# A change to a kernel

A Trainium2 kernel in Tile for eight cores. Each change is traced through the code before it is run; then its result is given, and at the end why.

## The inputs

From the reference program:

~~~python
kernel_name = 'mk_perceiver_d1_seqx_r2_d1a2cd'
~~~

The reference program's inputs, by name, type and shape, before any split over the cores:

~~~text
x: bfloat16 [8, 128, 512]
ctx_1024: bfloat16 [8, 2048, 512]
L0_xattn_Wq: bfloat16 [512, 512]
L0_xattn_Wk: bfloat16 [512, 512]
L0_xattn_Wv: bfloat16 [512, 512]
L0_xattn_Wo: bfloat16 [512, 512]
L0_attn_key: bfloat16 [1024, 2, 512]
L0_attn_value: bfloat16 [1024, 2, 512]
L0_attn_in_w: bfloat16 [1536, 512]
L0_attn_in_b: bfloat16 [1536]
L0_attn_out_w: bfloat16 [512, 512]
L0_attn_out_b: bfloat16 [512]
L0_ffn_router_w: bfloat16 [8, 512]
L0_ffn_w1: bfloat16 [8, 512, 2048]
L0_ffn_w2: bfloat16 [8, 2048, 512]
~~~

## The kernel

This version passes the check below.

~~~python
from concourse import mybir
import concourse.bass as bass
from concourse.masks import make_identity
from concourse.kernels.custom_comms.mesh import (
    tile_mesh_allgather_device,
    tile_mesh_einops_device,
)
G8 = [list(range(8))]
BF = mybir.dt.bfloat16
F32 = mybir.dt.float32
F16 = mybir.dt.float16
I32 = mybir.dt.int32
U32 = mybir.dt.uint32
AF = mybir.ActivationFunctionType
OP = mybir.AluOpType
AX = mybir.AxisListType
CORES = ("core_a", "core_b", "hbm")
RND = 1536.0
EPS = 1e-5
CAP = 321
ISQ = 1.0 / (32.0 ** 0.5)
SLOTS = [(0, 128), (128, 128), (256, 65)]
def input_shard_spec():
    return {
        "x": (CORES, None, None),
        "ctx_1024": (CORES, None, None),
        "L0_ffn_w1": (CORES, None, None),
        "L0_ffn_w2": (CORES, None, None),
    }
PIECES = [(0, 256), (256, 256)]
def layer_norm(nc, sb, x, out, cst, tag, parts=1):
    w = 512 // parts
    st = sb.tile([128, parts, 6], F32, name="ln_st_" + tag)
    mv = sb.tile([128, 2], F32, name="ln_mv_" + tag)
    lv = sb.tile([128, 1], F32, name="ln_lv_" + tag)
    rs = sb.tile([128, 1], F32, name="ln_rs_" + tag)
    for i in range(parts):
        nc.vector.bn_stats(st[:, i, :], x[:, i * w : (i + 1) * w])
    nc.vector.bn_aggr(mv[:], st[:])
    nc.scalar.activation(lv[:], mv[:, 1:2], AF.Ln, bias=cst["eps"][:])
    nc.scalar.activation(rs[:], lv[:], AF.Exp, scale=-0.5)
    nc.vector.tensor_scalar(out=out, in0=x, scalar1=mv[:, 0:1], scalar2=rs[:], op0=OP.subtract, op1=OP.mult)
def all_max(tc, sb, ps, m, cols, cst, tag, warm=None):
    nc = tc.nc
    n, k = m.shape[1], len(cols)
    ag = sb.tile([128, 8, n], F32, name="gm_ag_" + tag)
    tile_mesh_allgather_device(tc, ag[:], m[:], "R p f -> S p R f", replica_groups=G8)
    mr = sb.tile([128, k], F32, name="gm_mr_" + tag)
    dg = sb.tile([128, k, 128], F32, name="gm_dg_" + tag)
    pb = ps.tile([128, k, 128], F32, name="gm_pb_" + tag, tag="tiny", bufs=1)
    for i, (a, b) in enumerate(cols):
        nc.vector.tensor_reduce(out=mr[:, i : i + 1], in_=ag[:, :, a:b], op=OP.max, axis=AX.XY)
    for i in range(k):
        nc.vector.tensor_scalar(out=dg[:, i, :], in0=cst["identf"][:], scalar1=mr[:, i : i + 1], scalar2=None, op0=OP.mult)
        nc.tensor.matmul(pb[:, i, :], lhsT=cst["ones128"][:], rhs=dg[:, i, :], start=True, stop=True)
    return pb
def keep_warm(nc, ps_tile, cst, n):
    for _ in range(n):
        nc.tensor.matmul(ps_tile, lhsT=cst["warm"][:, 0:128], rhs=cst["warm"][:, 0:128], start=True, stop=True, skip_group_check=True)
def constants(nc, cp):
    c = {}
    nc.scalar.preload_act_table_set("natural_log_exp_and_others")
    c["eps"] = cp.tile([128, 1], F32, name="eps")
    nc.vector.memset(c["eps"][:], EPS)
    c["rnd"] = cp.tile([128, 1], F32, name="rnd")
    nc.vector.memset(c["rnd"][:], RND)
    c["warm"] = cp.tile([128, 512], BF, name="warm")
    nc.vector.memset(c["warm"][:], 0.0)
    c["identf"] = cp.tile([128, 128], F32, name="identf")
    make_identity(nc, c["identf"][:])
    c["ident"] = cp.tile([128, 128], BF, name="ident")
    nc.vector.tensor_copy(c["ident"][:], c["identf"][:])
    c["ones128"] = cp.tile([128, 128], F32, name="ones128")
    nc.gpsimd.memset(c["ones128"][:], 1.0)
    c["ones1"] = cp.tile([1, 128], BF, name="ones1")
    nc.vector.memset(c["ones1"][:], 1.0)
    c["ones32"] = cp.tile([128, 32], BF, name="ones32")
    nc.vector.memset(c["ones32"][:], 1.0)
    c["one8"] = cp.tile([128, 8], F32, name="one8")
    nc.vector.memset(c["one8"][:], 1.0)
    mi = cp.tile([128, 128], I32, name="mask_i")
    nc.gpsimd.iota(mi[:], pattern=[[-1, 128]], base=128, channel_multiplier=1)
    nc.vector.tensor_single_scalar(out=mi[:], in_=mi[:], scalar=3, op=OP.bitwise_and)
    mf = cp.tile([128, 128], F32, name="mask_f")
    nc.vector.tensor_copy(mf[:], mi[:])
    c["mk"] = cp.tile([128, 128], BF, name="mk")
    c["mq"] = cp.tile([128, 128], BF, name="mq")
    nc.vector.memset(c["mk"][:], 0.0)
    nc.vector.memset(c["mq"][:], 0.0)
    nc.vector.tensor_scalar(out=c["mk"][0:4, :], in0=mf[0:4, :], scalar1=0.0, scalar2=None, op0=OP.is_equal)
    nc.vector.tensor_scalar(out=c["mq"][0:4, :], in0=mf[0:4, :], scalar1=0.0, scalar2=1e30, op0=OP.is_equal, op1=OP.mult)
    nc.vector.memset(c["mk"][32:33, :], 1.0)
    nc.vector.memset(c["mq"][32:33, :], -1e30)
    kr = cp.tile([128, 128], F32, name="keyrow")
    nc.gpsimd.iota(kr[:], pattern=[[4, 4], [16, 8], [1, 4]], base=0, channel_multiplier=0, allow_small_or_imprecise_dtypes=True)
    kd = cp.tile([128, 128], F32, name="keydiag")
    nc.vector.tensor_mul(kd[:], kr[:], c["identf"][:])
    kc = cp.tile([128, 1], F32, name="keycol")
    nc.vector.reduce_sum(kc[:], kd[:], axis=AX.X)
    c["before"] = cp.tile([128, 128], BF, name="before")
    nc.vector.tensor_scalar(out=c["before"][:], in0=kr[:], scalar1=kc[:], scalar2=None, op0=OP.is_gt)
    c["slot"] = cp.tile([128, CAP], BF, name="slotiota")
    nc.gpsimd.iota(c["slot"][:], pattern=[[1, CAP]], base=-160, channel_multiplier=0, allow_small_or_imprecise_dtypes=True)
    c["iota8"] = cp.tile([128, 8], F32, name="iota8")
    nc.gpsimd.iota(c["iota8"][:], pattern=[[1, 8]], base=0, channel_multiplier=0, allow_small_or_imprecise_dtypes=True)
    return c
def load_inputs(tc, ins, kp, sb, pid):
    nc = tc.nc
    t = {}
    def plain(name, shape, src, pool, eng=nc.sync):
        t[name] = pool.tile(shape, BF, name=name)
        eng.dma_start(out=t[name][:], in_=src)
    def trans(name, src, rows, parts, pool):
        t[name] = pool.tile([128, 4, rows], BF, name=name)
        n = rows // parts
        for i in range(parts):
            nc.sync.dma_start_transpose(out=t[name][:, :, i * n : (i + 1) * n], in_=src[i * n : (i + 1) * n, :])
    ctx = ins["ctx_1024"][0]
    plain("x", [128, 512], ins["x"][0], kp, nc.scalar)
    trans("ctxT0", ctx[0:256, :], 256, 1, sb)
    trans("WkT", ins["L0_xattn_Wk"][:, :], 512, 1, sb)
    trans("ctxT1", ctx[256:512, :], 256, 1, sb)
    trans("WvT", ins["L0_xattn_Wv"][:, :], 512, 1, sb)
    trans("WqT", ins["L0_xattn_Wq"][:, :], 512, 1, sb)
    for c in range(1, 4):
        trans("ctxT%d" % (2 * c), ctx[512 * c : 512 * c + 256, :], 256, 1, sb)
        trans("ctxT%d" % (2 * c + 1), ctx[512 * c + 256 : 512 * c + 512, :], 256, 1, sb)
    trans("WoT", ins["L0_xattn_Wo"][:, :], 512, 1, sb)
    plain("rw", [8, 512], ins["L0_ffn_router_w"][:, :], kp)
    plain("ib", [1, 1536], ins["L0_attn_in_b"][:].unsqueeze(0), kp)
    plain("ob", [1, 512], ins["L0_attn_out_b"][:].unsqueeze(0), kp)
    t["wn"] = sb.tile([128, 2, 512], BF, name="wn")
    in_w, out_w = ins["L0_attn_in_w"], ins["L0_attn_out_w"]
    nc.scalar.dma_start(out=t["wn"][:, 0, :], in_=in_w[bass.ds(pid * 128, 128), :])
    nc.scalar.dma_start(out=t["wn"][0:64, 1, :], in_=in_w[bass.ds(pid * 64 + 1024, 64), :])
    nc.scalar.dma_start(out=t["wn"][64:128, 1, :], in_=out_w[bass.ds(pid * 64, 64), :])
    plain("w1", [128, 4, 2048], ins["L0_ffn_w1"][0].rearrange("(k p) f -> p k f", p=128), kp)
    plain("w2", [128, 16, 512], ins["L0_ffn_w2"][0].rearrange("(k p) f -> p k f", p=128), kp)
    return t
def cross_attention(tc, t, kp, sb, ps, cst, x1):
    nc = tc.nc
    W = Weights(tc, t, kp, sb, ps, cst)
    PE = mybir.EngineType.PE
    KT = [sb.tile([128, 4, 256], BF, name="KT%d" % c) for c in range(8)]
    V = [sb.tile([128, 512], BF, name="V%d" % i) for i in range(16)]
    QT = sb.tile([128, 4, 128], BF, name="QT")
    O = ps.tile([128, 4, 128], F32, name="O")
    den = ps.tile([128, 512], F32, name="den")
    PT, A = {}, {}
    rwT = kp.tile([128, 4, 8], BF, name="rwT")
    xn = sb.tile([128, 512], BF, name="xn")
    layer_norm(nc, sb, t["x"][:], xn[:], cst, "a")
    def k_group(c, gs):
        p = ps.tile([128, 512], F32, name="pk", tag="pj", bufs=2)
        for i, g in enumerate(gs):
            for e in range(4):
                nc.tensor.matmul(p[:, i * 256 : (i + 1) * 256], lhsT=t["WkT"][:, e, g * 128 : (g + 1) * 128], rhs=t["ctxT%d" % c][:, e, :], start=(e == 0), stop=(e == 3))
        nc.vector.tensor_copy(KT[c][:, gs[0] : gs[-1] + 1, :], p[:].rearrange("p (g k) -> p g k", g=len(gs)))
    def v_group(i):
        p = ps.tile([128, 512], F32, name="pv", tag="pj", bufs=2)
        o = (i % 2) * 128
        for e in range(4):
            nc.tensor.matmul(p[:], lhsT=t["ctxT%d" % (i // 2)][:, e, o : o + 128], rhs=t["WvT"][:, e, :], start=(e == 0), stop=(e == 3))
        nc.vector.tensor_copy(V[i][:], p[:])
    def scores(i):
        S = ps.tile([128, 4, 512], F32, name="S")
        o = (i % 2) * 128
        for g in range(4):
            for j in range(4):
                r = slice(32 * j, 32 * j + 32)
                nc.tensor.matmul(S[:, j, g * 128 : (g + 1) * 128], lhsT=KT[i // 2][r, g, o : o + 128], rhs=QT[r, g, :], start=True, stop=True)
        P = sb.tile([128, 4, 512], BF, name="P", bufs=6)
        nc.scalar.activation(P[:], S[:], AF.Exp, scale=ISQ)
        PT[i] = P
        if i % 2 and i < 14:
            A[i // 2] = sb.tile([128, 4, 512], BF, name="A", bufs=3)
            nc.vector.tensor_tensor(out=A[i // 2][:], in0=PT[i - 1][:], in1=P[:], op=OP.add)
    def row_sum(src, first, last):
        for j in range(4):
            nc.tensor.matmul(den[32 * j : 32 * j + 32, :], lhsT=cst["ones32"][:], rhs=src[:, j, :], start=first, stop=last, skip_group_check=True)
    def av(i):
        P = PT[i]
        for g in range(4):
            for j in range(4):
                h = g * 4 + j
                nc.tensor.matmul(O[32 * j : 32 * j + 32, g, :], lhsT=V[i][:, 32 * h : 32 * h + 32], rhs=P[:, j, g * 128 : (g + 1) * 128],
                                 start=(i == 0 and g == 0), stop=(i == 15), skip_group_check=True)
        if i >= 14:
            row_sum(P, False, i == 15)
        elif i % 2:
            row_sum(A[i // 2], i == 1, False)
    with tc.manual_schedule(engines={PE}):
        wp = ps.tile([128, 512], F32, name="wp", tag="pj", bufs=2)
        for i in range(10):
            nc.tensor.matmul(wp[:], lhsT=cst["warm"][:, 0:128], rhs=cst["warm"][:], start=True, stop=True)
        k_group(0, (0, 1))
        k_group(0, (2, 3))
        pt = ps.tile([128, 4, 128], BF, name="pt_a", tag="pj", bufs=2)
        for e in range(4):
            nc.tensor.transpose(pt[:, e, :], xn[:, e * 128 : (e + 1) * 128], cst["ident"][:])
        xnT = sb.tile([128, 4, 128], BF, name="xnT")
        nc.vector.tensor_copy(xnT[:], pt[:])
        k_group(1, (0, 1))
        k_group(1, (2, 3))
        v_group(0)
        v_group(1)
        pq = ps.tile([128, 4, 128], F32, name="pq", tag="pj", bufs=2)
        for g in range(4):
            for e in range(4):
                nc.tensor.matmul(pq[:, g, :], lhsT=t["WqT"][:, e, g * 128 : (g + 1) * 128], rhs=xnT[:, e, :], start=(e == 0), stop=(e == 3))
        nc.vector.tensor_copy(QT[:], pq[:])
        v_group(2)
        work = [("k", c, gs) for c in range(2, 8) for gs in ((0, 1), (2, 3))]
        order = work[:2]
        for n, k in enumerate(work[2:] + [None] * 3):
            order += [("v", n + 3, None)] + ([k] if k else [])
        done, adone, vdone = 0, 0, 3
        for i in range(16):
            scores(i)
            want = (i + 1) * len(order) // 15 if i < 15 else len(order)
            while adone < min(i, vdone - (1 if i < 14 else 0)):
                av(adone)
                adone += 1
            while done < want:
                kind, n, gs = order[done]
                if kind == "k":
                    k_group(n, gs)
                else:
                    v_group(n)
                    vdone += 1
                done += 1
            if i == 8:
                W.max_exchange()
                prw = ps.tile([128, 4, 8], BF, name="prw", tag="pj", bufs=2)
                for e in range(4):
                    nc.tensor.transpose(prw[:, e, :], t["rw"][:, e * 128 : (e + 1) * 128], cst["ident"][0:8, 0:8])
                nc.vector.tensor_copy(rwT[:], prw[:])
            if i == 10:
                W.quantise()
                W.finish()
        while adone < 16:
            av(adone)
            adone += 1
        wp = ps.tile([128, 512], F32, name="wp", tag="pj", bufs=2)
        keep_warm(nc, wp[:, 0:128], cst, 30)
    lden = sb.tile([128, 512], F32, name="lden")
    rden = sb.tile([128, 512], F32, name="rden")
    nc.scalar.activation(lden[:], den[:], AF.Ln)
    nc.scalar.activation(rden[:], lden[:], AF.Exp, scale=-1.0)
    OT = sb.tile([128, 4, 128], BF, name="OT")
    nc.vector.tensor_tensor(out=OT[:], in0=O[:], in1=rden[:].rearrange("p (g q) -> p g q", g=4), op=OP.mult)
    po = ps.tile([128, 512], F32, name="po", tag="pj", bufs=2)
    for g in range(4):
        nc.tensor.matmul(po[:], lhsT=OT[:, g, :], rhs=t["WoT"][:, g, :], start=(g == 0), stop=(g == 3))
    nc.vector.tensor_tensor(out=x1[:], in0=po[:], in1=t["x"][:], op=OP.add)
    return rwT, W
class Weights:
    def __init__(self, tc, t, kp, sb, ps, cst):
        self.tc, self.t, self.kp, self.sb, self.ps, self.cst = tc, t, kp, sb, ps, cst
        nc = tc.nc
        self.ws = kp.tile([128, 2], F32, name="ws")
        self.wi = kp.tile([128, 2], F32, name="wi")
        self.ws8 = kp.tile([128, 1], F32, name="ws8")
        self.wq = kp.tile([128, 8, 4, 256], BF, name="wq")
        self.brow = kp.tile([1, 1536], BF, name="brow")
    def max_exchange(self):
        nc, sb, t = self.tc.nc, self.sb, self.t
        wm = sb.tile([128, 2], F32, name="wm")
        for a in range(2):
            nc.vector.tensor_reduce(out=wm[:, a : a + 1], in_=t["wn"][:, a, :], op=OP.max, axis=AX.X, apply_absolute_value=True)
        ag = sb.tile([128, 8, 2], F32, name="wm_ag")
        last = ["WkT", "WqT", "WvT", "WoT"] + ["ctxT%d" % c for c in range(8)]
        for k, name in enumerate(last):
            nc.gpsimd.tensor_copy(ag[:, k // 2, k % 2 : k % 2 + 1], t[name][:, 3, -1:])
        tile_mesh_allgather_device(self.tc, ag[:], wm[:], "R p f -> S p R f", replica_groups=G8)
        mr = sb.tile([128, 2], F32, name="wm_mr")
        nc.vector.tensor_reduce(out=mr[:], in_=ag[:].rearrange("p r f -> p f r"), op=OP.max, axis=AX.X)
        dg = sb.tile([128, 2, 128], F32, name="wm_dg")
        for a in range(2):
            nc.vector.tensor_scalar(out=dg[:, a, :], in0=self.cst["identf"][:], scalar1=mr[:, a : a + 1], scalar2=None, op0=OP.mult)
        pb = self.ps.tile([128, 256], F32, name="wm_pb", tag="pj", bufs=2)
        nc.tensor.matmul(pb[:], lhsT=self.cst["ones128"][:], rhs=dg[:].rearrange("p a q -> p (a q)"), start=True, stop=True)
        mx = sb.tile([128, 2], F32, name="wm_mx")
        nc.vector.tensor_reduce(out=mx[:, 0:1], in_=pb[:, 0:192], op=OP.max, axis=AX.X)
        nc.vector.tensor_reduce(out=mx[:, 1:2], in_=pb[:, 192:256], op=OP.max, axis=AX.X)
        nc.vector.tensor_scalar(out=self.ws[:], in0=mx[:], scalar1=1.0 / 127.0, scalar2=1e-8, op0=OP.mult, op1=OP.max)
        nc.vector.reciprocal(self.wi[:], self.ws[:])
        nc.vector.tensor_scalar(out=self.ws8[:], in0=self.ws[:, 0:1], scalar1=1e8, scalar2=None, op0=OP.mult)
    def quantise(self):
        nc, sb, t = self.tc.nc, self.sb, self.t
        pt = self.ps.tile([128, 4, 2, 128], BF, name="wq_pt", tag="pj", bufs=2)
        for a in range(2):
            for e in range(4):
                nc.tensor.transpose(pt[:, e, a, :], t["wn"][:, a, e * 128 : (e + 1) * 128], self.cst["ident"][:])
        h = sb.tile([128, 4, 256], F16, name="wq_h")
        pv = pt[:].rearrange("p e a i -> p e (a i)")
        for a, b, k in ((0, 192, 0), (192, 256, 1)):
            nc.vector.tensor_scalar(out=h[:, :, a:b], in0=pv[:, :, a:b], scalar1=self.wi[:, k : k + 1], scalar2=RND, op0=OP.mult, op1=OP.add)
        self.mine = sb.tile([128, 1024], BF, name="wq_mine")
        nc.vector.tensor_scalar(out=self.mine[:], in0=h[:].rearrange("p e i -> p (e i)"), scalar1=RND + 127.0, scalar2=RND, op0=OP.min, op1=OP.subtract)
        nc.gpsimd.tensor_scalar(out=self.brow[:], in0=t["ib"][:], scalar1=self.wi[0:1, 0:1], scalar2=None, op0=OP.mult)
    def finish(self):
        tile_mesh_allgather_device(self.tc, self.wq[:].rearrange("p r e i -> p r (e i)"), self.mine[:], "R p f -> S p R f", replica_groups=G8)
    def block(self, w, e, g):
        return self.wq[:, 4 * w + g, e, 0:128]
    def whole(self, w, e):
        return self.wq[:, :, e, 64 * w : 64 * w + 64]
def self_attention(tc, t, W, sb, ps, cst, y1, x2):
    nc = tc.nc
    ws, ws8, brow = W.ws, W.ws8, W.brow
    def tiny(name, dt=F32, n=1):
        return sb.tile([128, n], dt, name=name)
    wt = ps.tile([128, 4, 512], F32, name="wt", tag="SH")
    warm = lambda n: keep_warm(nc, wt[:, 0, 0:128], cst, n)
    m1 = tiny("m1", n=3)
    PX = [ps.tile([128, 512], F32, name="px%d" % w, tag="px%d" % w) for w in range(3)]
    warm(8)
    nc.tensor.matmul(PX[2][:], lhsT=cst["ones1"][:], rhs=brow[:, 1024:1536], start=True, stop=False)
    for w in range(2):
        for g in range(4):
            f0 = w * 512 + g * 128
            nc.tensor.matmul(PX[w][:, g * 128 : (g + 1) * 128], lhsT=brow[:, f0 : f0 + 128], rhs=cst["ones1"][:], start=(g == 0), stop=False, skip_group_check=True)
    warm(36)
    xn = sb.tile([128, 512], BF, name="xn2")
    layer_norm(nc, sb, y1[:], xn[:], cst, "b")
    pt = ps.tile([128, 4, 128], BF, name="pt_b", tag="tiny")
    for e in range(4):
        nc.tensor.transpose(pt[:, e, :], xn[:, e * 128 : (e + 1) * 128], cst["ident"][:])
    warm(6)
    xnT = sb.tile([128, 4, 128], BF, name="xnT2")
    nc.vector.tensor_copy(xnT[:], pt[:])
    for e in range(4):
        nc.tensor.matmul(PX[2][:], lhsT=xnT[:, e, :], rhs=W.whole(2, e), start=False, stop=(e == 3))
    nc.vector.tensor_reduce(out=m1[:, 2:3], in_=PX[2][:], op=OP.max, axis=AX.X, apply_absolute_value=True)
    for w in range(2):
        for g in range(4):
            for e in range(4):
                nc.tensor.matmul(PX[w][:, g * 128 : (g + 1) * 128], lhsT=W.block(w, e, g), rhs=xnT[:, e, :], start=False, stop=(e == 3), skip_group_check=True)
        nc.vector.tensor_reduce(out=m1[:, w : w + 1], in_=PX[w][:], op=OP.max, axis=AX.X, apply_absolute_value=True)
    warm(20)
    c1 = all_max(tc, sb, ps, m1, [(0, 3), (0, 1)], cst, "1")
    warm(36)
    g1, g1q = tiny("g1"), tiny("g1q")
    nc.vector.tensor_reduce(out=g1[:], in_=c1[:, 0, :], op=OP.max, axis=AX.X)
    rg = tiny("rg")
    nc.vector.reciprocal(rg[:], g1[:])
    sxa = tiny("sxa")
    nc.vector.tensor_scalar(out=sxa[:], in0=g1[:], scalar1=ws[:, 0:1], scalar2=1.0 / 127.0, op0=OP.mult, op1=OP.mult)
    r = tiny("r")
    nc.vector.tensor_scalar(out=r[:], in0=rg[:], scalar1=127.0, scalar2=ws8[:], op0=OP.mult, op1=OP.min)
    X16 = sb.tile([128, 3, 512], F16, name="X16")
    XI = sb.tile([128, 3, 512], BF, name="XI")
    nc.scalar.activation(X16[:, 0, :], PX[0][:], AF.Identity, bias=cst["rnd"][:], scale=r[:])
    nc.scalar.activation(X16[:, 1, :], PX[1][:], AF.Identity, bias=cst["rnd"][:], scale=r[:])
    nc.vector.tensor_reduce(out=g1q[:], in_=c1[:, 1, :], op=OP.max, axis=AX.X)
    sx = tiny("sx")
    nc.vector.tensor_scalar(out=sx[:], in0=sxa[:], scalar1=1e-8, scalar2=None, op0=OP.max)
    mq = tiny("mq", F16)
    nc.vector.tensor_scalar(out=mq[:], in0=g1q[:], scalar1=r[:], scalar2=RND, op0=OP.mult, op1=OP.add)
    sxq = tiny("sxq")
    nc.vector.tensor_scalar(out=sxq[:], in0=sx[:], scalar1=ISQ * 1e8, scalar2=None, op0=OP.mult)
    mqi = tiny("mqi")
    nc.vector.tensor_scalar(out=mqi[:], in0=mq[:], scalar1=-RND, scalar2=None, op0=OP.add)
    sx8 = tiny("sx8")
    nc.vector.tensor_scalar(out=sx8[:], in0=sx[:], scalar1=1e8, scalar2=None, op0=OP.mult)
    rq = tiny("rq")
    nc.vector.reciprocal(rq[:], mqi[:])
    sqa = tiny("sqa")
    nc.vector.tensor_scalar(out=sqa[:], in0=mqi[:], scalar1=sx[:], scalar2=ISQ / 127.0, op0=OP.mult, op1=OP.mult)
    rat = tiny("rat")
    nc.vector.tensor_scalar(out=rat[:], in0=rq[:], scalar1=127.0, scalar2=sxq[:], op0=OP.mult, op1=OP.min)
    nc.vector.tensor_scalar(out=XI[:, 0, :], in0=X16[:, 0, :], scalar1=RND + 127.0, scalar2=RND, op0=OP.min, op1=OP.subtract)
    sq = tiny("sq")
    nc.vector.tensor_scalar(out=sq[:], in0=sqa[:], scalar1=1e-8, scalar2=None, op0=OP.max)
    q16 = sb.tile([128, 512], F16, name="q16")
    nc.vector.tensor_scalar(out=q16[:], in0=XI[:, 0, :], scalar1=rat[:], scalar2=RND, op0=OP.mult, op1=OP.add)
    nc.vector.tensor_scalar(out=XI[:, 1, :], in0=X16[:, 1, :], scalar1=RND + 127.0, scalar2=RND, op0=OP.min, op1=OP.subtract)
    QI = sb.tile([128, 512], BF, name="QI")
    nc.vector.tensor_scalar(out=QI[:], in0=q16[:], scalar1=RND + 127.0, scalar2=RND, op0=OP.min, op1=OP.subtract)
    nc.scalar.activation(X16[:, 2, :], PX[2][:], AF.Identity, bias=cst["rnd"][:], scale=r[:])
    ssc = tiny("ssc")
    nc.vector.tensor_scalar(out=ssc[:], in0=sq[:], scalar1=sx[:], scalar2=None, op0=OP.mult)
    nc.vector.tensor_scalar(out=XI[:, 2, :], in0=X16[:, 2, :], scalar1=RND + 127.0, scalar2=RND, op0=OP.min, op1=OP.subtract)
    S = ps.tile([128, 4, 512], F32, name="S2", tag="SH")
    for j in range(4):
        nc.tensor.matmul(S[:, j, 0:128], lhsT=cst["mk"][:], rhs=cst["mq"][:], start=True, stop=False, skip_group_check=True)
    for g in range(4):
        for j in range(4):
            rr = slice(32 * j, 32 * j + 32)
            for c in range(4):
                q = slice(g * 128 + 32 * c, g * 128 + 32 * c + 32)
                nc.tensor.matmul(S[32 * c : 32 * c + 32, j, 32 * g : 32 * g + 32], lhsT=QI[rr, q], rhs=XI[rr, 1, q], start=False, stop=True,
                                 tile_position=(32 * j, 32 * c), skip_group_check=True)
    SM = sb.tile([128, 16, 32], F32, name="SM")
    mxr = tiny("mxr", n=16)
    E = sb.tile([128, 16, 32], BF, name="E")
    sm = tiny("sm", n=16)
    rsm = tiny("rsm", n=16)
    Pn = sb.tile([128, 16, 32], BF, name="Pn")
    PTq = sb.tile([128, 512], BF, name="PTq")
    for hf in range(2):
        hs = slice(8 * hf, 8 * hf + 8)
        Sv = S[:, 2 * hf : 2 * hf + 2, 0:128].rearrange("p j (g k) -> p j g k", g=4)
        nc.vector.tensor_reduce(out=mxr[:, hs].rearrange("p (j g) -> p j g", j=2), in_=Sv, op=OP.max, axis=AX.X)
        nc.vector.tensor_tensor(out=SM[:, hs, :].rearrange("p (j g) k -> p j g k", j=2), in0=Sv,
                                in1=mxr[:, hs].rearrange("p (j g) -> p j g", j=2).unsqueeze(3).to_broadcast([128, 2, 4, 32]), op=OP.subtract)
        nc.scalar.activation(E[:, hs, :], SM[:, hs, :], AF.Exp, scale=ssc[:])
    keep_warm(nc, PX[0][:, 0:128], cst, 50)
    hh = [slice(0, 8), slice(8, 16)]
    def norm(hf, eng):
        eng.tensor_tensor(out=Pn[:, hh[hf], :], in0=E[:, hh[hf], :], in1=rsm[:, hh[hf]].unsqueeze(2).to_broadcast([128, 8, 32]), op=OP.mult)
    for hf in range(2):
        nc.vector.reduce_sum(sm[:, hh[hf]], E[:, hh[hf], :], axis=AX.X)
        nc.vector.reciprocal(rsm[:, hh[hf]], sm[:, hh[hf]])
    norm(0, nc.gpsimd)
    norm(1, nc.vector)
    for hf in range(2):
        nc.vector.transpose(PTq[:, 256 * hf : 256 * hf + 256], Pn[:, hh[hf], :].rearrange("p h k -> p (h k)"))
    H = ps.tile([128, 4, 512], F32, name="H2", tag="SH")
    for j in range(4):
        for g in range(4):
            for c in range(4):
                rr = slice(32 * c, 32 * c + 32)
                h = g * 4 + j
                o = (j * 4 + g) * 32
                nc.tensor.matmul(H[32 * j : 32 * j + 32, c, 32 * g : 32 * g + 32], lhsT=XI[rr, 2, 32 * h : 32 * h + 32], rhs=PTq[rr, o : o + 32], start=True, stop=True,
                                 tile_position=(32 * c, 32 * j), skip_group_check=True)
    Hv = H[:, :, 0:128]
    m2 = tiny("m2")
    nc.vector.tensor_reduce(out=m2[:], in_=Hv, op=OP.max, axis=AX.XY, apply_absolute_value=True)
    keep_warm(nc, PX[0][:, 0:128], cst, 18)
    c2 = all_max(tc, sb, ps, m2, [(0, 1)], cst, "2")
    keep_warm(nc, PX[0][:, 0:128], cst, 24)
    g2 = tiny("g2")
    nc.vector.tensor_reduce(out=g2[:], in_=c2[:, 0, :], op=OP.max, axis=AX.X)
    rg2 = tiny("rg2")
    nc.vector.reciprocal(rg2[:], g2[:])
    rh = tiny("rh")
    nc.vector.tensor_scalar(out=rh[:], in0=rg2[:], scalar1=127.0, scalar2=sx8[:], op0=OP.mult, op1=OP.min)
    h16 = sb.tile([128, 4, 128], F16, name="h16")
    h16v, Hq = h16[:].rearrange("p g (c q) -> p c g q", c=4), Hv.rearrange("p c (g q) -> p c g q", g=4)
    nc.scalar.activation(h16v[:, 2:4], Hq[:, 2:4], AF.Identity, bias=cst["rnd"][:], scale=rh[:])
    nc.vector.tensor_scalar(out=h16v[:, 0:2], in0=Hq[:, 0:2], scalar1=rh[:], scalar2=RND, op0=OP.mult, op1=OP.add)
    HI = sb.tile([128, 4, 128], BF, name="HI")
    nc.vector.tensor_scalar(out=HI[:], in0=h16[:], scalar1=RND + 127.0, scalar2=RND, op0=OP.min, op1=OP.subtract)
    sh = tiny("sh")
    nc.vector.tensor_scalar(out=sh[:], in0=g2[:], scalar1=sx[:], scalar2=1.0 / 127.0, op0=OP.mult, op1=OP.mult)
    so = tiny("so")
    nc.vector.tensor_scalar(out=so[:], in0=sh[:], scalar1=1e-8, scalar2=ws[:, 1:2], op0=OP.max, op1=OP.mult)
    rso = tiny("rso")
    nc.vector.reciprocal(rso[:], so[:])
    orow = sb.tile([1, 512], BF, name="orow")
    nc.vector.tensor_scalar(out=orow[:], in0=t["ob"][:], scalar1=rso[0:1, :], scalar2=None, op0=OP.mult)
    so8 = tiny("so8")
    nc.vector.tensor_scalar(out=so8[:], in0=so[:], scalar1=1e8, scalar2=None, op0=OP.mult)
    py = [ps.tile([128, 256], F32, name="py%d" % i, tag=("px0", "px2")[i]) for i in range(2)]
    m3 = tiny("m3", n=2)
    for i in range(2):
        cs = slice(4 * i, 4 * i + 4)
        for g in range(4):
            nc.tensor.matmul(py[i][:], lhsT=HI[:, g, :], rhs=W.whole(3, g)[:, cs, :], start=(g == 0), stop=False)
        nc.tensor.matmul(py[i][:], lhsT=cst["ones1"][:], rhs=orow[:, 256 * i : 256 * i + 256], start=False, stop=True)
        nc.vector.tensor_reduce(out=m3[:, i : i + 1], in_=py[i][:], op=OP.max, axis=AX.X, apply_absolute_value=True)
    keep_warm(nc, PX[1][:, 0:128], cst, 18)
    c3 = all_max(tc, sb, ps, m3, [(0, 2)], cst, "3")
    keep_warm(nc, PX[1][:, 0:128], cst, 50)
    g3 = tiny("g3")
    nc.vector.tensor_reduce(out=g3[:], in_=c3[:, 0, :], op=OP.max, axis=AX.X)
    rg3 = tiny("rg3")
    nc.vector.reciprocal(rg3[:], g3[:])
    ry = tiny("ry")
    nc.vector.tensor_scalar(out=ry[:], in0=rg3[:], scalar1=127.0, scalar2=so8[:], op0=OP.mult, op1=OP.min)
    sya = tiny("sya")
    nc.vector.tensor_scalar(out=sya[:], in0=g3[:], scalar1=so[:], scalar2=1.0 / 127.0, op0=OP.mult, op1=OP.mult)
    y16 = sb.tile([128, 512], F16, name="y16")
    YI = sb.tile([128, 512], BF, name="YI")
    a, b = slice(0, 256), slice(256, 512)
    nc.scalar.activation(y16[:, b], py[1][:], AF.Identity, bias=cst["rnd"][:], scale=ry[:])
    nc.vector.tensor_scalar(out=y16[:, a], in0=py[0][:], scalar1=ry[:], scalar2=RND, op0=OP.mult, op1=OP.add)
    sy = tiny("sy")
    nc.vector.tensor_scalar(out=sy[:], in0=sya[:], scalar1=1e-8, scalar2=None, op0=OP.max)
    for h in (a, b):
        nc.vector.tensor_scalar(out=YI[:, h], in0=y16[:, h], scalar1=RND + 127.0, scalar2=RND, op0=OP.min, op1=OP.subtract)
    for h in (a, b):
        nc.vector.scalar_tensor_tensor(out=x2[:, h], in0=YI[:, h], scalar=sy[:], in1=y1[:, h], op0=OP.mult, op1=OP.add)
def route(tc, sb, ps, cst, xf, rwT):
    nc = tc.nc
    pt = ps.tile([128, 4, 128], BF, name="pt_c", tag="m", bufs=4)
    for e in range(4):
        nc.tensor.transpose(pt[:, e, :], xf[:, e * 128 : (e + 1) * 128], cst["ident"][:])
    xfT = sb.tile([128, 4, 128], BF, name="xfT")
    nc.vector.tensor_copy(xfT[:], pt[:])
    pl = ps.tile([128, 8], F32, name="pl", tag="tiny", bufs=1)
    for e in range(4):
        nc.tensor.matmul(pl[:], lhsT=xfT[:, e, :], rhs=rwT[:, e, :], start=(e == 0), stop=(e == 3))
    top = sb.tile([128, 8], F32, name="top")
    nc.vector.max(top[:], pl[:])
    tix = sb.tile([128, 8], U32, name="tix")
    nc.vector.max_index(tix[:], top[:], pl[:])
    tif = sb.tile([128, 2], F32, name="tif")
    nc.vector.tensor_copy(tif[:], tix[:, 0:2])
    o0 = sb.tile([128, 8], F32, name="o0")
    nc.vector.tensor_scalar(out=o0[:], in0=cst["iota8"][:], scalar1=tif[:, 0:1], scalar2=None, op0=OP.is_equal)
    M = sb.tile([128, 8, 1], BF, name="M")
    nc.vector.scalar_tensor_tensor(out=M[:, :, 0], in0=cst["iota8"][:], scalar=tif[:, 1:2], in1=o0[:], op0=OP.is_equal, op1=OP.add)
    return M, (top, tif, o0)
def gates(nc, sb, cst, top, tif, o0):
    nl1 = sb.tile([128, 1], F32, name="nl1")
    nc.vector.tensor_scalar(out=nl1[:], in0=top[:, 0:1], scalar1=-1.0, scalar2=None, op0=OP.mult)
    e2 = sb.tile([128, 1], F32, name="e2")
    nc.scalar.activation(e2[:], top[:, 1:2], AF.Exp, bias=nl1[:])
    sw = sb.tile([128, 1], F32, name="sw")
    nc.scalar.activation(sw[:], e2[:], AF.Silu)
    o1 = sb.tile([128, 8], F32, name="o1")
    nc.vector.tensor_scalar(out=o1[:], in0=cst["iota8"][:], scalar1=tif[:, 1:2], scalar2=None, op0=OP.is_equal)
    dn = sb.tile([128, 1], F32, name="dn")
    nc.vector.tensor_scalar(out=dn[:], in0=e2[:], scalar1=1.0, scalar2=None, op0=OP.add)
    g0 = sb.tile([128, 1], F32, name="g0")
    nc.vector.reciprocal(g0[:], dn[:])
    o2 = sb.tile([128, 8], F32, name="o2")
    nc.vector.scalar_tensor_tensor(out=o2[:], in0=o1[:], scalar=e2[:], in1=o0[:], op0=OP.mult, op1=OP.add)
    G = sb.tile([128, 8], F32, name="G")
    nc.vector.tensor_scalar(out=G[:], in0=o2[:], scalar1=g0[:], scalar2=None, op0=OP.mult)
    return G
def experts(tc, t, sb, ps, cst, rwT, x2, outs):
    nc = tc.nc
    xf = sb.tile([128, 512], BF, name="xf")
    layer_norm(nc, sb, x2[:], xf[:], cst, "c", parts=2)
    XA = [sb.tile([128, 8, 256], BF, name="XA%d" % h) for h in range(2)]
    tile_mesh_allgather_device(tc, XA[0][:], xf[:, 0:256], "R p f -> S p R f", replica_groups=G8)
    M, chosen = route(tc, sb, ps, cst, xf, rwT)
    wt = ps.tile([128, 128], F32, name="wt3", tag="dt", bufs=2)
    keep_warm(nc, wt[:], cst, 30)
    MR = sb.tile([128, 8, 1], BF, name="MR")
    tile_mesh_einops_device(tc, MR[:], M[:], rearrange="R p S f -> S p R f", replica_groups=G8)
    tile_mesh_allgather_device(tc, XA[1][:], xf[:, 256:512], "R p f -> S p R f", replica_groups=G8)
    res = sb.tile([128, 512], F32, name="res")
    nc.gpsimd.tensor_tensor(out=res[:], in0=x2[:], in1=xf[:], op=OP.add)
    G = gates(nc, sb, cst, *chosen)
    pr = ps.tile([128, 1], F32, name="pr", tag="tiny", bufs=1)
    for r in range(8):
        nc.tensor.matmul(pr[:], lhsT=cst["before"][:], rhs=MR[:, r, :], start=(r == 0), stop=(r == 7))
    incl = sb.tile([128, 8], F32, name="incl")
    nc.vector.tensor_tensor_scan(incl[:], cst["one8"][:], MR[:, :, 0], 0.0, op0=OP.mult, op1=OP.add)
    off = sb.tile([128, 8], F32, name="off")
    nc.vector.tensor_scalar(out=off[:], in0=MR[:, :, 0], scalar1=-4097.0, scalar2=4096.0 - 160.0, op0=OP.mult, op1=OP.add)
    offi = sb.tile([128, 8], F32, name="offi")
    nc.vector.tensor_tensor(out=offi[:], in0=off[:], in1=incl[:], op=OP.add)
    sl = sb.tile([128, 8], F32, name="sl")
    nc.vector.tensor_scalar(out=sl[:], in0=offi[:], scalar1=pr[:], scalar2=None, op0=OP.add)
    D = [sb.tile([128, CAP], BF, name="D%d" % r) for r in range(8)]
    for r in range(8):
        nc.vector.tensor_scalar(out=D[r][:], in0=cst["slot"][:], scalar1=sl[:, r : r + 1], scalar2=None, op0=OP.is_equal)
    SO = sb.tile([128, 8], F32, name="SO")
    tile_mesh_einops_device(tc, SO[:].unsqueeze(2), sl[:].unsqueeze(2), rearrange="R p S f -> S p R f", replica_groups=G8)
    bufT = [sb.tile([128, CAP], BF, name="bufT%d" % e) for e in range(4)]
    pd = [ps.tile([128, CAP], F32, name="pd%d" % e, tag="m", bufs=4) for e in range(4)]
    for h in range(2):
        for r in range(8):
            for e in range(2):
                nc.tensor.matmul(pd[2 * h + e][:], lhsT=XA[h][:, r, e * 128 : (e + 1) * 128], rhs=D[r][:], start=(r == 0), stop=(r == 7))
    for e in range(4):
        (nc.vector.tensor_copy if e % 2 else nc.scalar.copy)(bufT[e][:], pd[e][:])
    hT = [sb.tile([128, CAP], BF, name="hT%d" % f) for f in range(16)]
    Dg = [sb.tile([128, CAP], BF, name="Dg%d" % r) for r in range(8)]
    for r in range(8):
        nc.vector.tensor_scalar(out=Dg[r][:], in0=cst["slot"][:], scalar1=SO[:, r : r + 1], scalar2=G[:, r : r + 1], op0=OP.is_equal, op1=OP.mult)
    for f in range(16):
        ph = ps.tile([128, CAP], F32, name="ph", tag="m", bufs=4)
        for e in range(4):
            nc.tensor.matmul(ph[:], lhsT=t["w1"][:, e, f * 128 : (f + 1) * 128], rhs=bufT[e][:], start=(e == 0), stop=(e == 3))
        nc.scalar.activation(hT[f][:], ph[:], AF.Silu)
    DT = sb.tile([128, 3, 1024], BF, name="DT")
    for s, (o, n) in enumerate(SLOTS):
        pdt = ps.tile([128, 1024], BF, name="pdt", tag="dt", bufs=2)
        for r in range(8):
            nc.tensor.transpose(pdt[0:n, r * 128 : (r + 1) * 128], Dg[r][:, o : o + n], cst["ident"][:])
        nc.vector.tensor_copy(DT[0:n, s, :], pdt[0:n, :])
    ov = outs[0].rearrange("l (c b r) d -> c l b r d", c=4, b=4)
    def combine(i, oa, ob, a, w):
        pc = ps.tile([128, w], F32, name="pc", tag="dt", bufs=2)
        for s, (o, n) in enumerate(SLOTS):
            for r in range(8):
                rhs = oa[:, r, s, :] if s < 2 else ob[:, r, :]
                nc.tensor.matmul(pc[:], lhsT=DT[0:n, s, r * 128 : (r + 1) * 128], rhs=rhs, start=(s == 0 and r == 0), stop=(s == 2 and r == 7))
        fin = sb.tile([128, w], BF, name="fin%d" % i)
        nc.vector.tensor_tensor(out=fin[:], in0=pc[:], in1=res[:, a : a + w], op=OP.add)
        FA = sb.tile([128, 8, w], BF, name="FA%d" % i)
        tile_mesh_allgather_device(tc, FA[:], fin[:], "R p f -> S p R f", replica_groups=G8)
        for c in range(4):
            eng = (nc.sync, nc.scalar)[c % 2]
            eng.dma_start(out=ov[c][:, :, :, a : a + w].rearrange("l b r d -> l (b r) d"), in_=FA[32 * c : 32 * c + 32, :, :])
    pend = []
    for i, (a, w) in enumerate(PIECES):
        og = sb.tile([128, 2, w], BF, name="og%d" % i)
        oh = sb.tile([65, w], BF, name="oh%d" % i)
        oa = sb.tile([128, 8, 2, w], BF, name="oa%d" % i)
        ob = sb.tile([65, 8, w], BF, name="ob%d" % i)
        for s, (o, n) in enumerate(SLOTS):
            p2 = ps.tile([128, w], F32, name="p2", tag="m", bufs=4)
            for f in range(16):
                nc.tensor.matmul(p2[0:n, :], lhsT=hT[f][:, o : o + n], rhs=t["w2"][:, f, a : a + w], start=(f == 0), stop=(f == 15))
            nc.vector.tensor_copy(og[:, s, :] if s < 2 else oh[:], p2[0:n, :])
            if s == 1:
                tile_mesh_allgather_device(tc, oa[:].rearrange("p r s f -> p r (s f)"), og[:].rearrange("p s f -> p (s f)"), "R p f -> S p R f", replica_groups=G8)
        tile_mesh_allgather_device(tc, ob[:], oh[:], "R p f -> S p R f", replica_groups=G8)
        pend.append((i, oa, ob, a, w))
    for args in pend:
        combine(*args)
def kernel(tc, ins, outs):
    nc = tc.nc
    pid = nc.scalar.partition_id()
    with tc.sbuf_pool(name="const", bufs=1) as cp, tc.sbuf_pool(name="keep", bufs=1) as kp:
        cst = constants(nc, cp)
        x1 = kp.tile([128, 512], BF, name="x1")
        with tc.sbuf_pool(name="s1", bufs=1) as sb:
            t = load_inputs(tc, ins, kp, sb, pid)
            with tc.psum_pool(name="ps1", bufs=1) as ps:
                rwT, W = cross_attention(tc, t, kp, sb, ps, cst, x1)
        with tc.sbuf_pool(name="s2", bufs=1, reuse_waits="tile") as sb:
            y1 = sb.tile([128, 512], BF, name="y1")
            tile_mesh_einops_device(tc, y1[:], x1[:], rearrange="R (c b S) f -> S (c R b) f", sizes={"c": 4, "b": 4}, replica_groups=G8)
            x2 = sb.tile([128, 512], F32, name="x2")
            with tc.psum_pool(name="ps2", bufs=1, reuse_waits="tile") as ps:
                with tc.manual_schedule(engines={mybir.EngineType.PE, mybir.EngineType.DVE, mybir.EngineType.Activation, mybir.EngineType.Pool}):
                    self_attention(tc, t, W, sb, ps, cst, y1, x2)
            with tc.psum_pool(name="ps3", bufs=1, reuse_waits="tile") as ps:
                experts(tc, t, sb, ps, cst, rwT, x2, outs)
~~~

## The check

Each version is built for the chip and then run in the instruction-level simulator with its race detector on. The run must end, and the outputs must be finite and agree with the reference within bounds. A version can fail by a data race, a semaphore race, a deadlock, NaN or inf, wrong values, a read of memory that it has not written, or a refusal by the build. The simulator fills memory that was never written with NaN and refuses most reads of bytes that still belong to an earlier tile. Tile gives a tile its slot at its first write; tiles of one tag take their slots in the order in which the code first writes them, while other ready work may be reordered; a deadlock over slots is found when the kernel is built.

## Change 1, to the kernel above

~~~diff
--- before.py
+++ after.py
@@ -117,8 +117,9 @@
             nc.sync.dma_start_transpose(out=t[name][:, :, i * n : (i + 1) * n], in_=src[i * n : (i + 1) * n, :])
     ctx = ins["ctx_1024"][0]
     plain("x", [128, 512], ins["x"][0], kp, nc.scalar)
+    trans("WkT0", ins["L0_xattn_Wk"][0:256, :], 256, 1, sb)
     trans("ctxT0", ctx[0:256, :], 256, 1, sb)
-    trans("WkT", ins["L0_xattn_Wk"][:, :], 512, 1, sb)
+    trans("WkT1", ins["L0_xattn_Wk"][256:512, :], 256, 1, sb)
     trans("ctxT1", ctx[256:512, :], 256, 1, sb)
     trans("WvT", ins["L0_xattn_Wv"][:, :], 512, 1, sb)
     trans("WqT", ins["L0_xattn_Wq"][:, :], 512, 1, sb)
@@ -131,9 +132,9 @@
     plain("ob", [1, 512], ins["L0_attn_out_b"][:].unsqueeze(0), kp)
     t["wn"] = sb.tile([128, 2, 512], BF, name="wn")
     in_w, out_w = ins["L0_attn_in_w"], ins["L0_attn_out_w"]
-    nc.scalar.dma_start(out=t["wn"][:, 0, :], in_=in_w[bass.ds(pid * 128, 128), :])
-    nc.scalar.dma_start(out=t["wn"][0:64, 1, :], in_=in_w[bass.ds(pid * 64 + 1024, 64), :])
-    nc.scalar.dma_start(out=t["wn"][64:128, 1, :], in_=out_w[bass.ds(pid * 64, 64), :])
+    nc.sync.dma_start(out=t["wn"][:, 0, :], in_=in_w[bass.ds(pid * 128, 128), :])
+    nc.sync.dma_start(out=t["wn"][0:64, 1, :], in_=in_w[bass.ds(pid * 64 + 1024, 64), :])
+    nc.sync.dma_start(out=t["wn"][64:128, 1, :], in_=out_w[bass.ds(pid * 64, 64), :])
     plain("w1", [128, 4, 2048], ins["L0_ffn_w1"][0].rearrange("(k p) f -> p k f", p=128), kp)
     plain("w2", [128, 16, 512], ins["L0_ffn_w2"][0].rearrange("(k p) f -> p k f", p=128), kp)
     return t
@@ -154,8 +155,8 @@
         p = ps.tile([128, 512], F32, name="pk", tag="pj", bufs=2)
         for i, g in enumerate(gs):
             for e in range(4):
-                nc.tensor.matmul(p[:, i * 256 : (i + 1) * 256], lhsT=t["WkT"][:, e, g * 128 : (g + 1) * 128], rhs=t["ctxT%d" % c][:, e, :], start=(e == 0), stop=(e == 3))
-        nc.vector.tensor_copy(KT[c][:, gs[0] : gs[-1] + 1, :], p[:].rearrange("p (g k) -> p g k", g=len(gs)))
+                nc.tensor.matmul(p[:, i * 256 : (i + 1) * 256], lhsT=t["WkT%d" % (g // 2)][:, e, g % 2 * 128 : g % 2 * 128 + 128], rhs=t["ctxT%d" % c][:, e, :], start=(e == 0), stop=(e == 3))
+        nc.vector.tensor_copy(KT[c][:, gs[0] : gs[-1] + 1, :], p[:, 0 : 256 * len(gs)].rearrange("p (g k) -> p g k", g=len(gs)))
     def v_group(i):
         p = ps.tile([128, 512], F32, name="pv", tag="pj", bufs=2)
         o = (i % 2) * 128
@@ -172,9 +173,9 @@
         P = sb.tile([128, 4, 512], BF, name="P", bufs=6)
         nc.scalar.activation(P[:], S[:], AF.Exp, scale=ISQ)
         PT[i] = P
-        if i % 2 and i < 14:
+        if i % 2 and i < 12:
             A[i // 2] = sb.tile([128, 4, 512], BF, name="A", bufs=3)
-            nc.vector.tensor_tensor(out=A[i // 2][:], in0=PT[i - 1][:], in1=P[:], op=OP.add)
+            nc.gpsimd.tensor_tensor(out=A[i // 2][:], in0=PT[i - 1][:], in1=P[:], op=OP.add)
     def row_sum(src, first, last):
         for j in range(4):
             nc.tensor.matmul(den[32 * j : 32 * j + 32, :], lhsT=cst["ones32"][:], rhs=src[:, j, :], start=first, stop=last, skip_group_check=True)
@@ -185,10 +186,11 @@
                 h = g * 4 + j
                 nc.tensor.matmul(O[32 * j : 32 * j + 32, g, :], lhsT=V[i][:, 32 * h : 32 * h + 32], rhs=P[:, j, g * 128 : (g + 1) * 128],
                                  start=(i == 0 and g == 0), stop=(i == 15), skip_group_check=True)
-        if i >= 14:
+        if i >= 12:
             row_sum(P, False, i == 15)
-        elif i % 2:
-            row_sum(A[i // 2], i == 1, False)
+        if i % 2 and 5 <= i:
+            p = (i - 5) // 2
+            row_sum(A[p], p == 0, False)
     with tc.manual_schedule(engines={PE}):
         wp = ps.tile([128, 512], F32, name="wp", tag="pj", bufs=2)
         for i in range(10):
@@ -203,31 +205,34 @@
         k_group(1, (0, 1))
         k_group(1, (2, 3))
         v_group(0)
-        v_group(1)
         pq = ps.tile([128, 4, 128], F32, name="pq", tag="pj", bufs=2)
         for g in range(4):
             for e in range(4):
                 nc.tensor.matmul(pq[:, g, :], lhsT=t["WqT"][:, e, g * 128 : (g + 1) * 128], rhs=xnT[:, e, :], start=(e == 0), stop=(e == 3))
         nc.vector.tensor_copy(QT[:], pq[:])
+        v_group(1)
         v_group(2)
-        work = [("k", c, gs) for c in range(2, 8) for gs in ((0, 1), (2, 3))]
-        order = work[:2]
-        for n, k in enumerate(work[2:] + [None] * 3):
-            order += [("v", n + 3, None)] + ([k] if k else [])
-        done, adone, vdone = 0, 0, 3
+        v_group(3)
+        work = [("k", c, (g,)) for c in range(2, 8) for g in range(4)]
+        order = work[:6]
+        for n in range(12):
+            order += [("v", n + 4, None)] + work[2 * n + 6 : 2 * n + 8]
+        cost = {"k": 1, "v": 2}
+        total = sum(cost[k[0]] for k in order[:-2])
+        done, adone, vdone, spent = 0, 0, 4, 0
         for i in range(16):
             scores(i)
-            want = (i + 1) * len(order) // 15 if i < 15 else len(order)
             while adone < min(i, vdone - (1 if i < 14 else 0)):
                 av(adone)
                 adone += 1
-            while done < want:
+            while done < len(order) and (i == 15 or (done < len(order) - 2 and spent < (i + 1) * total / 15)):
                 kind, n, gs = order[done]
                 if kind == "k":
                     k_group(n, gs)
                 else:
                     v_group(n)
                     vdone += 1
+                spent += cost[kind]
                 done += 1
             if i == 8:
                 W.max_exchange()
@@ -269,7 +274,7 @@
         for a in range(2):
             nc.vector.tensor_reduce(out=wm[:, a : a + 1], in_=t["wn"][:, a, :], op=OP.max, axis=AX.X, apply_absolute_value=True)
         ag = sb.tile([128, 8, 2], F32, name="wm_ag")
-        last = ["WkT", "WqT", "WvT", "WoT"] + ["ctxT%d" % c for c in range(8)]
+        last = ["WkT0", "WkT1", "WqT", "WvT", "WoT"] + ["ctxT%d" % c for c in range(8)]
         for k, name in enumerate(last):
             nc.gpsimd.tensor_copy(ag[:, k // 2, k % 2 : k % 2 + 1], t[name][:, 3, -1:])
         tile_mesh_allgather_device(self.tc, ag[:], wm[:], "R p f -> S p R f", replica_groups=G8)
@@ -437,12 +442,12 @@
     nc.vector.reciprocal(rg2[:], g2[:])
     rh = tiny("rh")
     nc.vector.tensor_scalar(out=rh[:], in0=rg2[:], scalar1=127.0, scalar2=sx8[:], op0=OP.mult, op1=OP.min)
-    h16 = sb.tile([128, 4, 128], F16, name="h16")
-    h16v, Hq = h16[:].rearrange("p g (c q) -> p c g q", c=4), Hv.rearrange("p c (g q) -> p c g q", g=4)
+    h16 = sb.tile([128, 4, 4, 32], F16, name="h16")
+    h16v, Hq = h16[:], Hv.rearrange("p c (g q) -> p c g q", g=4)
     nc.scalar.activation(h16v[:, 2:4], Hq[:, 2:4], AF.Identity, bias=cst["rnd"][:], scale=rh[:])
     nc.vector.tensor_scalar(out=h16v[:, 0:2], in0=Hq[:, 0:2], scalar1=rh[:], scalar2=RND, op0=OP.mult, op1=OP.add)
     HI = sb.tile([128, 4, 128], BF, name="HI")
-    nc.vector.tensor_scalar(out=HI[:], in0=h16[:], scalar1=RND + 127.0, scalar2=RND, op0=OP.min, op1=OP.subtract)
+    nc.vector.tensor_scalar(out=HI[:].rearrange("p g (c q) -> p g c q", c=4), in0=h16[:].rearrange("p c g q -> p g c q"), scalar1=RND + 127.0, scalar2=RND, op0=OP.min, op1=OP.subtract)
     sh = tiny("sh")
     nc.vector.tensor_scalar(out=sh[:], in0=g2[:], scalar1=sx[:], scalar2=1.0 / 127.0, op0=OP.mult, op1=OP.mult)
     so = tiny("so")
@@ -463,7 +468,7 @@
         nc.vector.tensor_reduce(out=m3[:, i : i + 1], in_=py[i][:], op=OP.max, axis=AX.X, apply_absolute_value=True)
     keep_warm(nc, PX[1][:, 0:128], cst, 18)
     c3 = all_max(tc, sb, ps, m3, [(0, 2)], cst, "3")
-    keep_warm(nc, PX[1][:, 0:128], cst, 50)
+    keep_warm(nc, PX[1][:, 0:128], cst, 60)
     g3 = tiny("g3")
     nc.vector.tensor_reduce(out=g3[:], in_=c3[:, 0, :], op=OP.max, axis=AX.X)
     rg3 = tiny("rg3")
@@ -527,19 +532,20 @@
     xf = sb.tile([128, 512], BF, name="xf")
     layer_norm(nc, sb, x2[:], xf[:], cst, "c", parts=2)
     XA = [sb.tile([128, 8, 256], BF, name="XA%d" % h) for h in range(2)]
-    tile_mesh_allgather_device(tc, XA[0][:], xf[:, 0:256], "R p f -> S p R f", replica_groups=G8)
+    tile_mesh_allgather_device(tc, XA[0][:], xf[:, 0:256], "R p f -> S p R f", replica_groups=G8, stream="b")
     M, chosen = route(tc, sb, ps, cst, xf, rwT)
     wt = ps.tile([128, 128], F32, name="wt3", tag="dt", bufs=2)
-    keep_warm(nc, wt[:], cst, 30)
+    keep_warm(nc, wt[:], cst, 32)
     MR = sb.tile([128, 8, 1], BF, name="MR")
     tile_mesh_einops_device(tc, MR[:], M[:], rearrange="R p S f -> S p R f", replica_groups=G8)
-    tile_mesh_allgather_device(tc, XA[1][:], xf[:, 256:512], "R p f -> S p R f", replica_groups=G8)
+    tile_mesh_allgather_device(tc, XA[1][:], xf[:, 256:512], "R p f -> S p R f", replica_groups=G8, stream="c")
     res = sb.tile([128, 512], F32, name="res")
     nc.gpsimd.tensor_tensor(out=res[:], in0=x2[:], in1=xf[:], op=OP.add)
     G = gates(nc, sb, cst, *chosen)
     pr = ps.tile([128, 1], F32, name="pr", tag="tiny", bufs=1)
     for r in range(8):
         nc.tensor.matmul(pr[:], lhsT=cst["before"][:], rhs=MR[:, r, :], start=(r == 0), stop=(r == 7))
+    keep_warm(nc, wt[:], cst, 12)
     incl = sb.tile([128, 8], F32, name="incl")
     nc.vector.tensor_tensor_scan(incl[:], cst["one8"][:], MR[:, :, 0], 0.0, op0=OP.mult, op1=OP.add)
     off = sb.tile([128, 8], F32, name="off")
@@ -586,7 +592,7 @@
         fin = sb.tile([128, w], BF, name="fin%d" % i)
         nc.vector.tensor_tensor(out=fin[:], in0=pc[:], in1=res[:, a : a + w], op=OP.add)
         FA = sb.tile([128, 8, w], BF, name="FA%d" % i)
-        tile_mesh_allgather_device(tc, FA[:], fin[:], "R p f -> S p R f", replica_groups=G8)
+        tile_mesh_allgather_device(tc, FA[:], fin[:], "R p f -> S p R f", replica_groups=G8, stream="bc"[i % 2])
         for c in range(4):
             eng = (nc.sync, nc.scalar)[c % 2]
             eng.dma_start(out=ov[c][:, :, :, a : a + w].rearrange("l b r d -> l (b r) d"), in_=FA[32 * c : 32 * c + 32, :, :])
@@ -603,13 +609,13 @@
             nc.vector.tensor_copy(og[:, s, :] if s < 2 else oh[:], p2[0:n, :])
             if s == 1:
                 tile_mesh_allgather_device(tc, oa[:].rearrange("p r s f -> p r (s f)"), og[:].rearrange("p s f -> p (s f)"), "R p f -> S p R f", replica_groups=G8)
-        tile_mesh_allgather_device(tc, ob[:], oh[:], "R p f -> S p R f", replica_groups=G8)
+        tile_mesh_allgather_device(tc, ob[:], oh[:], "R p f -> S p R f", replica_groups=G8, stream="b")
         pend.append((i, oa, ob, a, w))
     for args in pend:
         combine(*args)
 def kernel(tc, ins, outs):
     nc = tc.nc
-    pid = nc.scalar.partition_id()
+    pid = nc.sync.partition_id()
     with tc.sbuf_pool(name="const", bufs=1) as cp, tc.sbuf_pool(name="keep", bufs=1) as kp:
         cst = constants(nc, cp)
         x1 = kp.tile([128, 512], BF, name="x1")
~~~

### Trace

1. The diff, hunk by hunk.
- `load_inputs`: tile `WkT` [128,4,512] becomes `WkT0` and `WkT1`, each [128,4,256]; the three `wn` loads move from the scalar queue to sync.
- `k_group`: reads `WkT%d`, accepts one g, copies only `256 * len(gs)` columns of the `pj` bank.
- `scores`: the pair sums A stop at i < 12 and run on `nc.gpsimd`; tag A keeps bufs=3.
- `av`: direct row sums for i >= 12; pair sums delayed, p = (i-5)//2.
- Schedule: `pq` before `v_group(1)`, `v_group(3)` up front, single-g k items, a cost budget.
- `max_exchange`: 13 names in `last`, written into `wm_ag` [128,8,2].
- `h16` becomes [128,4,4,32] in c,g,q order; the permutation moves to the `HI` instruction.
- `keep_warm` counts change, and 12 new matmuls go to `wt` (tag dt).
- `stream="b"`/`"c"` on five collective call lines.
- `pid` comes from `nc.sync`.

2. `WkT` split. `trans("WkT0", Wk[0:256])` fills all 256 columns, since rows=256 and parts=1. For g=0,1 the slice is `WkT0[:, e, 0:128]` and `[128:256]`; g=2,3 use `WkT1`, holding rows 256 to 511. `g % 2 * 128` parses as (g%2)*128, so g=3 gives 128:256. The same weights reach each g. No use of the name `WkT` remains: the other user, `last`, is renamed. The bytes equal the old tile's total.

3. `wn` and `pid`. The loads use `bass.ds(pid * 128, 128)` on the sync queue, and pid is now the sync engine's value. Does another engine use pid? It is passed only to `load_inputs` and appears only in those three lines. The 64+64 partition halves still fill `wn[:,1,:]`. Plain loads next to transposes need nothing, by the Trainium skill's DMA page. Closed.

4. `k_group` with one g. p is [128,512]; i=0 writes 0:256, and the copy reads `p[:, 0 : 256]` into `KT[c][:, g : g+1, :]`. Does it read the unwritten half? No. With two g's, the second start clears the bank's bits after the first 256 columns finished accumulating, so the data stay. Closed.

5. The order list. `work` has 24 k items. `order` is 6 k, then v4 with two k's, and so on to v12 with c7 g2,g3, then v13, v14, v15: 36 items. `total` = 24 + 10*2 = 44; the budget at i is 2.933(i+1).
- i=0: spent 3 (c2 g0-2). i=1: av(0), spent 6, so KT[2] is complete before scores(4).
- i=2: av(1), v4 and c3 g2, spent 9. i=3: av(2), c3 g3, v5, spent 12; KT[3] is ready for i=6.
- i=4: av(3), spent 16 with v6. i=5: av(4), c4 g2,g3, spent 18; KT[4] is ready for i=8.
- i=6: av(5), v7, c5 g0, 21. i=7: av(6), v8, 24. i=8: av(7), c5 g2,g3, v9, 28; KT[5] is ready for i=10.
- i=9: av(8), 30. i=10: limit min(10,9)=9, no av; v10, c6 g2, 33. i=11: av(9), c6 g3, v11, 36; KT[6] is ready for i=12.
- i=12: av(10), 40 with v12. i=13: av(11); budget 41.07, so 40 goes to 41, then 41 < 41.07 takes c7 g3, 42. KT[7] is complete before scores(14).
- i=14: limit 13, av(12); v13, spent 44, done=34 stops.
- i=15: av(13), then v14, v15; after the loop av(14), av(15).
Every V[i] and KT slice is written before its first reader in code order.

6. Row sums. A[0..5] come from scores 1,3,5,7,9,11. av(5) uses A[0], 7 A[1], 9 A[2], 11 A[3], 13 A[4], 15 A[5]. P12 to P15 are added directly. All sixteen blocks are counted once. The first write to `den` is av(5) with p == 0, start=True; row_sum(P12) comes later. Does a later j's start clear an earlier j? Each j writes a different 32-partition quadrant, and the PSUM page puts the zero region at bank × quadrants. Closed.

7. At i=15 `row_sum(P, False, True)` precedes `row_sum(A[5], False, False)`: a matmul after stop, and `den` is then read with its last flag not stop. Is a sum lost? The PSUM page says last_mm behaves as 0x0 and bits stay set until the next first_mm, so A[5] is added. `skip_group_check=True` is on these matmuls. What the builder does beyond that is not printed; the values are right.

8. Slots of A. A[3], first written at scores(7), needs A[0]'s read in av(5), issued at i=6. A[4] at scores(9) needs av(7), at i=8. A[5] at scores(11) needs A[2]'s read in av(9), which PE issues after scores(11) in the same trip. Is that a cycle? The Pool add for A[5] waits for av(9); PE needs A[5] only in av(15). Between them, do PE's scores depend on the waiting Pool add? scores(12) needs exp(11), whose P slot came from P5: av(5) and the A[2] add, both earlier. P12 to P15 need P6 to P9, whose adds are A[3] and A[4]. av(9) itself needs A[2], V[9], P9. No cycle.

9. P slots (bufs=6). The latest is P15, needing P9: read by the A[4] add and av(9) at i=11. P10 and P11 are never reused. Exp therefore always has a slot freed by earlier PE work. S is one tile of 4 banks; with O, den and two pj it is 8 banks, as before.

10. The gpsimd add: P and A are SBUF bf16, so GpSimd's ban on PSUM is not touched. Each core handles its own partitions; exp and the matmul readers are on other engines and tracked by Tile. Could Pool's waiting add hold back the `max_exchange` copies? At i=8 the adds issued so far are A[0..3], with A[3] waiting on av(5), already before them on PE. `quantise` at i=10 follows A[4], waiting on av(7). No hold-up into a cycle.

11. `max_exchange`: k up to 12 gives `ag[:, 6, 0:1]`, inside 8×2. Both halves of Wk and all other transposed tiles are read before the allgather overwrites `ag`. The guard keeping transposes apart from incoming writes stays complete.

12. `h16`. `h16v[:, 2:4]` and `[:, 0:2]` write all c. HI(g, c*32+q) reads h16(c,g,q), which held Hq(c,g,q); before, h16(g,c,q) held the same value. Three free dims with shapes [4,4,32] agree on both sides. The partition dim is untouched.

13. Warm matmuls. `wt` is never read; the 12 extra come after the `pr` chain and write the `wt` slot. dt has two slots: `wt`, `pdt`, then the third tile waits for the release of `wt` after its last matmul. Those need only `cst["warm"]`, so nothing circular. `pr` has its own bank (tag tiny). The 60 matmuls to `PX[1]` come after the last PX[1] reader.

14. Streams. XA[0] on b, XA[1] on c, MR and SO on the default, ob on b, FA0 on b, FA1 on c. Destinations are distinct tiles: XA0, XA1, oa, ob, FA each per i. Sources `xf` halves, `oh`, `fin` are also distinct per i and never rewritten. Readers follow through Tile's tracking. The definition of the `stream` argument and its semaphores is left out, so the printed lines show no shared count to judge. Repeated use of b (XA0, ob0, ob1, FA0) repeats the pattern of one stream used several times, but its ordering is inside the helper.

15. Weighing. No printed line yields a fault: indices, slots, sums and layouts all close. The riskiest new access is the A[5] slot reuse on Pool, closed by `row_sum(A[p], p == 0, False)` in av(9), which needs nothing from A[5]. Left over are the unseen stream semaphores and the stop-then-accumulate on `den`. The forecast is a pass.

Verdict before the run: it passes the check (chance of passing: 82 in 100).

### Result

The version passed the check.

## Why change 1 passed

A near version read memory that it had not written, or went out of bounds:

~~~text
concourse.bass_interp.WorkerFailure: Worker process crashed during simulation: 1 (exit code 1), 2 (exit code 1), 3 (exit code 1), 4 (exit code 1), 5 (exit code 1), 6 (exit code 1), 7 (exit code 1), 8 (exit code 1)
Worker 1 raised RuntimeError: Attempt to read data for sbuf tensor KT7_210 (id: 58) accessed memory that's uninitialized
(The other workers' errors are in this exception's `raised`, and on stderr.)
~~~

From that version to this one:

~~~diff
--- before.py
+++ after.py
@@ -215,7 +215,7 @@
         v_group(3)
         work = [("k", c, (g,)) for c in range(2, 8) for g in range(4)]
-        order = work[:4]
+        order = work[:6]
         for n in range(12):
-            order += [("v", n + 4, None)] + work[2 * n + 4 : 2 * n + 6]
+            order += [("v", n + 4, None)] + work[2 * n + 6 : 2 * n + 8]
         cost = {"k": 1, "v": 2}
         total = sum(cost[k[0]] for k in order[:-2])
~~~

The easiest place to break was `scores(14)`, which reads all four g slices of `KT[7]`. The loop runs `scores(i)` before that trip's groups, so `("k", 7, (3,))` must be issued by the end of trip 13.

With `order = work[:6]`, c7 g2 and g3 follow v12. The total is 44, so trip 13's limit is 14*44/15 = 41.07. Trip 12 ends at 40. In trip 13, g2 makes 41, and 41 < 41.07 still admits g3. The margin is 0.07 of a cost unit.

The near version has `order = work[:4]`, with `work[2 * n + 4 : 2 * n + 6]` after each v. The total is again 44, but c7 g2 and g3 now follow v13. Trip 12 ends at 39 with c7 g0. Trip 13 issues g1 (40) and v13 (42), then stops. `scores(14)` therefore reads `KT[7][r, 2, ...]` unwritten; g2 and g3 come only afterwards. The message names KT7 and uninitialised memory, which fits; it does not give the slice or the instruction.

The rule, from the code and the message, is that a tile's reader must come after its writer in code order. Starting with six k groups keeps the k groups ahead.

The trace in hindsight. Step 5 decided it: its recount gives "40 goes to 41, then 41 < 41.07 takes c7 g3, 42", so KT[7] is complete before `scores(14)`. Its other trips recount correctly.

Step 1 is false in `stream="b"`/`"c"` "on five collective call lines". There are four: `XA[0]`, `XA[1]`, `FA` and `ob`.

Step 14 rested on the left-out stream semaphores. Step 7 left the builder's view of a matmul after stop open. The pass settles both for this build and simulator only; a chip run is not run.

To carry over. When a cost budget decides how work is interleaved, recompute each trip's spent total against its limit, and check that each tile's last writer is issued before the trip whose scores read it.
